# A change to a kernel

A Trainium2 kernel in raw Bass. Each change is traced through the code before it is run; then its result is given, and at the end why.

## The inputs

From the reference program:

~~~python
kernel_name = 'mk_xattn_ffn_d1_seqx_r8_5c5219'
~~~

The reference program's inputs, by name, type and shape:

~~~text
x: float32 [1, 1024, 128]
ctx_1024: float32 [1, 6404, 128]
mask_BxS2_bf1: bool [1, 6404]
L0_xattn_Wq: float32 [128, 1024]
L0_xattn_Wk: float32 [128, 256]
L0_xattn_Wv: float32 [128, 256]
L0_xattn_Wo: float32 [1024, 128]
L0_xattn_rel_pos_bias: float32 [16, 384]
L0_ffn_weight: float32 [128, 128]
L0_ffn_aux_weight1: float32 [128, 128]
L0_ffn_aux_weight2: float32 [128, 128]
L0_ffn_bias: float32 [128]
~~~

## The kernel

This version passes the check below. Parts that the changes do not touch are left out, as marked.

~~~python
from contextlib import ExitStack
import concourse.bass as bass
from concourse import mybir
ALU = mybir.AluOpType
ACT = mybir.ActivationFunctionType
AX = mybir.AxisListType
F32 = mybir.dt.float32
F32R = mybir.dt.float32r
BF16 = mybir.dt.bfloat16
F16 = mybir.dt.float16
I32 = mybir.dt.int32
U8 = mybir.dt.uint8
P = 128
ROWS = 1024
KEYS = 6404
# ... lines 16 to 18 left out
REP = HEADS // GROUPS
D = 64
CLIP = 383
ALL_TILES = -(-KEYS // 256) * 2
KEYS_PAD = ALL_TILES * P
PAD_TILES = ALL_TILES - KEYS // P
TILES = -(-KEYS // P)
KEY_ITEMS = ALL_TILES // 2
QUERY_ITEMS = ROWS // P * 2
RING = 4
SPARE_PARTS = 6
assert TILES * P % SPARE_PARTS == 0 and 2 * SPARE_PARTS <= QUERY_ITEMS
FIRST_TILES = 12
TABLE_TILES = (slice(0, FIRST_TILES), slice(FIRST_TILES, ALL_TILES))
VALUES_AT = {}
for _v in range(KEY_ITEMS):
    VALUES_AT.setdefault(1 + _v * (QUERY_ITEMS - 1) // KEY_ITEMS, []).append(_v)
UNIT = 512
HALVES = ROWS // UNIT
BLOCKS = UNIT // P
VCOLS = 2 * D + 1
ONES = 2 * D
MASKED = -1.0e9
PEN = float(2 ** 30)
ROW_NEGMAX_HI, ROW_PEN, ROW_NEGMAX_LO = 64, 65, 96
EPS = 1e-5
PIECE = 512
PIECES = -(-KEYS // PIECE)
SEEKS = BLOCKS * PIECES
LOAD = 2 * PIECE
LOADS = -(-KEYS // LOAD)
LOAD_TILES = LOAD // P
FIRST_PIECE = 3
A_BUFS = 3
S_BUFS = 3
P_BUFS = 6
STEPS = HALVES * TILES
assert STEPS % S_BUFS == 0 and STEPS % P_BUFS == 0
PAIRED = (range(12, 32), range(62, 84))
LAG = 5
def piece_width(c):
    return min(PIECE, KEYS - c * PIECE)
def any_near(low, keys, rows):
    return low + keys - 1 + rows - 1 > ROWS - 1 - CLIP and low < ROWS - 1 + CLIP
def near_pair(half, r, c):
    return any_near(c * PIECE + half * UNIT + r * P, piece_width(c), 2 * P)
BAND = [[t for t in range(TILES) if any_near(t * P + u * UNIT, P, UNIT)] for u in range(HALVES)]
BAND_PER_HEAD = sum(map(len, BAND))
PIECE_ORDER = [(FIRST_PIECE + c) % PIECES for c in range(PIECES)]
# ... lines 68 to 75 stand in the diff
QUIET = range(11, 20)
QUIET_PACE = 1.0
SEEK_AT = {}
_pace = [QUIET_PACE if j in QUIET else 1.0 for j in range(TILES)]
for _i in range(SEEKS):
# ... lines 81 to 87 stand in the diff
PE_STEPS = []
for _s in range(0, STEPS, 2):
    PE_STEPS += [(_s, _s + 1)] if any(_s in pairs for pairs in PAIRED) else [(_s,), (_s + 1,)]
ROW_PLACE = min(SEEK_AT[ROW_STEP - TILES])
ROUND_STEPS = (5, 7)
assert all(min(i for i in near) > max(SEEK_AT[ROUND_STEPS[-1] + 1]) for near in NEAR)
POOL_STEPS = [0, 2, 4, 6, 8, 50, 52, 54, 56]
LOW = []
for _s in range(0, STEPS, 2):
    LOW += [(_s, 1), (_s + 1, 1)] if _s in POOL_STEPS else [(_s, 2)]
LOW_DVE = [f for f, n in LOW if f not in POOL_STEPS]
FAR_STEP = SHIFT
def attention(nc, ins, out):
    outer = ExitStack()
    with outer:
        scr = {"k": nc.dram_tensor("k_scr", [2, GROUPS * D, KEYS_PAD], F32, kind="Internal").ap(),
               "q": nc.dram_tensor("q_scr", [2, HEADS * D, ROWS], F32, kind="Internal").ap(),
               "v": nc.dram_tensor("v_scr", [GROUPS, P, ALL_TILES * VCOLS], F16, kind="Internal").ap()}
        v_scale = outer.enter_context(nc.sbuf_tensor("v_scale", [P, 1], F32))
        keys = Keys(nc, outer)
        project(nc, ins, scr, v_scale, keys)
        attn = outer.enter_context(nc.sbuf_tensor("attn", [P, ROWS // P, HEADS * D], F32))
        den = outer.enter_context(nc.sbuf_tensor("den", [P, ROWS // P, HEADS], F32))
        attend(nc, ins, scr, v_scale, keys, attn, den)
        finish(nc, ins, attn, den, out)
class Keys:
    def __init__(self, nc, ctx):
        kcols = TILES * P
        self.hilo = ctx.enter_context(nc.sbuf_tensor("k_hilo", [P, kcols], F32R))
        self.high = ctx.enter_context(nc.sbuf_tensor("k_high", [P, kcols], F32R))
        self.seek = ctx.enter_context(nc.sbuf_tensor("k_seek", [P, kcols], F32R))
        self.s_seek = [ctx.enter_context(nc.semaphore(f"a_ks{c}")) for c in range(LOADS)]
        self.s_scores = [ctx.enter_context(nc.semaphore(f"a_k{c}")) for c in range(LOADS)]
    def cols(self, c):
        return slice(c * LOAD, min((c + 1) * LOAD, TILES * P))
    def load_seek(self, sp, scr, g, c):
        sp.dma_start(self.seek[0:D, self.cols(c)].bitcast(F32), scr["k"][0, bass.ds(g * D, D), self.cols(c)]
                     ).then_inc(self.s_seek[c], 16)
    def load_scores(self, sp, scr, g, c):
        for part, to in enumerate((self.hilo[0:D, self.cols(c)], self.hilo[D:P, self.cols(c)])):
            sp.dma_start(to.bitcast(F32), scr["k"][part, bass.ds(g * D, D), self.cols(c)]
                         ).then_inc(self.s_scores[c], 16)
        sp.dma_start(self.high[0:D, self.cols(c)].bitcast(F32), scr["k"][0, bass.ds(g * D, D), self.cols(c)]
                     ).then_inc(self.s_scores[c], 16)
def layer_norm(dve, act, x, xc, sq, st, s_dve, s_act, base_dve, base_act, factor, role):
    mean, var, sd, rs = (st[:, i, :] for i in range(4))
    wide = x.shape
    if role == "act":
        act.wait_ge(s_dve, base_dve + 6)
        act.activation(sd, var, ACT.Sqrt).then_inc(s_act, 1)
        return
    dve.tensor_reduce(mean, x, AX.X, ALU.add).then_inc(s_dve, 1)
# ... lines 140 to 142 left out
    dve.tensor_tensor(xc, x, mean.unsqueeze(2).to_broadcast(wide), ALU.add).then_inc(s_dve, 1)
# ... lines 144 to 146 left out
    dve.tensor_reduce(var, sq, AX.X, ALU.add).then_inc(s_dve, 1)
    dve.wait_ge(s_dve, base_dve + 5)
    dve.tensor_scalar(var, var, 1.0 / DM, EPS, ALU.mult, ALU.add).then_inc(s_dve, 1)
# ... lines 150 to 155 left out
def project(nc, ins, scr, v_scale, keys):
    with ExitStack() as ctx:
        def sb(name, shape, dt):
            return ctx.enter_context(nc.sbuf_tensor(name, shape, dt))
        def sem(name):
            return ctx.enter_context(nc.semaphore(name))
# ... lines 162 to 187 left out
        prod = ctx.enter_context(nc.psum_tensor("prod", [P, 2, 512], F32))
# ... lines 189 to 222 left out
        k_dst = scr["k"].rearrange("part (pair p) k -> part p pair k", p=P)
        q_dst = scr["q"].rearrange("part (pair p) k -> part p pair k", p=P)
        def after(eng, sem_, value):
            if not isinstance(value, int) or value > 0:
                eng.wait_ge(sem_, value)
        def through(eng, first, count, early, ahead=0, late=None):
# ... lines 229 to 234 left out
            start = first + RING + ahead
            loops = (first + count - start) // RING if count > QUERY_ITEMS else 0
            for n in range(first, start):
                step(n, n % RING, n // RING, with_late=n - ahead >= first)
            if loops:
                with eng.Fori(0, loops) as j:
                    for i in range(start, start + RING):
                        step(j * RING + i, i % RING, j + i // RING)
            for n in range(start + loops * RING, first + count + ahead):
                step(n, n % RING, n // RING, with_early=n < first + count)
        def with_values(early, ahead, late, value):
            for n in range(KEY_ITEMS, KEY_ITEMS + QUERY_ITEMS + ahead):
# ... lines 247 to 250 left out
                for v in VALUES_AT.get(n - KEY_ITEMS, []):
# ... lines 252 to 254 left out
        def _(sp):
            def load_context(n, place, v=None):
                tile = n if v is None else v
                sp.dma_start(ctxT[:, place, :], ins["ctxT"][:, bass.ds(tile * 2 * P, 2 * P)]
# ... lines 259 to 268 left out
            def load_late():
                for to, name in ((wq[:, :], "wq"), (wv[:, :], "wv"), (cos_q[:, :, :], "cos_q"),
                                 (sin_q[:, :, :], "sin_q"), (valid[:, :], "valid")):
                    sp.dma_start(to, ins[name]).then_inc(s_late, 16)
# ... lines 273 to 279 left out
            def key_item(n, place, turn):
# ... lines 281 to 290 left out
                store(n, place, lambda part: k_dst[part, :, :, bass.ds(n * 2 * P, 2 * P)])
            def queries(n, place, turn):
                r, half = divmod(n - KEY_ITEMS, 2)
                store(n, place, lambda part: q_dst[part, :, half * 4:(half + 1) * 4, r * P:(r + 1) * P])
            def values(n, place, turn):
# ... lines 296 to 301 left out
                sp.dma_start(scr["v"].rearrange("g p n -> p g n")[:, :, bass.ds(v * 2 * VCOLS, 2 * VCOLS)],
# ... lines 303 to 320 left out
        def _(pe):
            def project_keys(n, place, turn):
                pe.wait_ge(s_ctx[place], (turn + 1) * 16)
                after(pe, s_terms, n - 1)
# ... lines 325 to 328 left out
            def transpose_keys(n, place, turn):
                pe.wait_ge(s_rot, n + 1)
                after(pe, s_lo, n - 1)
                for pair in range(2):
                    for t in range(2):
                        mm = pe.transpose(turned[:, place % 2, (pair * 2 + t) * P:(pair * 2 + t + 1) * P],
                                          rot[:, place % 2, t * 256 + pair * P:t * 256 + (pair + 1) * P],
                                          ident[:, :])
                mm.then_inc(s_turn, 1)
            def project_queries(n, place, turn):
                r, half = divmod(n - KEY_ITEMS, 2)
# ... lines 340 to 342 left out
            def transpose_queries(n, place, turn):
                pe.wait_ge(s_rot, n + 1)
                pe.wait_ge(s_lo, n - 1)
                for pair in range(4):
                    cols = slice(pair * P, (pair + 1) * P)
                    mm = pe.transpose(turned[:, place % 2, cols], rot[:, place % 2, cols], ident[:, :])
                mm.then_inc(s_turn, 1)
            def project_values(n, place, turn):
# ... lines 351 to 353 left out
                after(pe, s_vl, n - KEY_ITEMS - 1)
# ... lines 355 to 370 left out
        def _(dve):
            def terms(n, place, shape, cos, sin):
                dve.wait_ge(s_proj, n + 1)
                after(dve, s_rot, n - 1)
# ... lines 375 to 378 left out
                src, to = view(prod[:, place % 2, :]), view(t_sin[:, place % 2, :])
# ... lines 380 to 382 left out
                for a, b in ((0, 1), (1, 0)):
                    at = lead + (slice(a * D // 2, (a + 1) * D // 2),)
                    other = lead + (slice(b * D // 2, (b + 1) * D // 2),)
                    mm = dve.tensor_tensor(to[at], src[other], sin[at].to_broadcast(half), ALU.mult)
# ... lines 387 to 398 left out
            def key_terms(n, place, turn):
                if isinstance(n, int) and 2 * n in (0, FIRST_TILES - 2):
                    mask_tables(min(n, 1))
                tiles = bass.ds(n * 2, 2)
# ... lines 403 to 406 left out
                dve.tensor_reduce(fresh[:, place:place + 1], ctxT[:, place, :], AX.X, ALU.max,
# ... lines 408 to 410 left out
            def query_terms(n, place, turn):
                r, half = divmod(n - KEY_ITEMS, 2)
# ... lines 413 to 439 left out
            dve.tensor_reduce(bound[:, 0:1], largest[:, :], AX.X, ALU.max).then_inc(s_bnd, 1)
            dve.tensor_reduce(bound[:, 1:2], wv[:, :], AX.X, ALU.max, apply_absolute_value=True
# ... lines 442 to 454 left out
            dve.tensor_scalar(wv[:, :], wv[:, :], v_scale[:, :], None, ALU.mult).then_inc(s_bnd, 1)
            with_values(query_terms, 2, low, value_low)
        @block.scalar
        def _(act):
            def high(n, place, turn):
                act.wait_ge(s_turn, n + 1)
                after(act, s_out[place], turn * 32)
                act.activation(parts[:, place, 0, :], turned[:, place % 2, :], ACT.Copy).then_inc(s_hi, 1)
            def value_high(n, place, turn):
                v = n - KEY_ITEMS
                act.wait_ge(s_v, v + 1)
                before = turn - KEY_ITEMS // RING - (place < KEY_ITEMS % RING)
                after(act, s_vout[place], before * 16)
                src = v_ps[:, place % 2, :].rearrange("p (t g n) -> p g t n", t=2, n=D)
                act.activation(vst[:, place, :, :, 0:D], src, ACT.Copy).then_inc(s_vh, 1)
            def spare_rows(n, place, turn):
                part = n - KEY_ITEMS
                if part < 2 * SPARE_PARTS:
                    to, cols = (keys.seek, keys.high)[part // SPARE_PARTS], TILES * P // SPARE_PARTS
                    cols = slice(part % SPARE_PARTS * cols, (part % SPARE_PARTS + 1) * cols)
                    act.activation(to[D:P, cols], mask_row[D:P, cols], ACT.Identity, scale=row_const[D:P, 0:1],
                                   bias=row_const[D:P, 1:2])
            layer_norm(None, act, x[:, :, :], xc[:, :, :], sq[:, :, :], st, s_ln, s_sqrt, 0, 0, 1.0, "act")
            through(act, 0, KEY_ITEMS, high)
            act.wait_ge(s_spare, 32)
            with_values(spare_rows, 2, high, value_high)
        @block.gpsimd
        def _(pool):
            def rotate(n, place, turn):
                pool.wait_ge(s_terms, n + 1)
                after(pool, s_turn, n - 1)
                pool.tensor_tensor(rot[:, place % 2, :], t_cos[:, place % 2, :], t_sin[:, place % 2, :], ALU.add
                                   ).then_inc(s_rot, 1)
            pool.memset(vst[:, :, :, :, ONES], 1.0).then_inc(s_ones, 1)
            through(pool, 0, KEY_ITEMS, rotate)
            through(pool, KEY_ITEMS, QUERY_ITEMS, rotate)
            pool.wait_ge(s_late, 16 * 5)
            last = (2 * KEY_ITEMS - 1) % RING
            pool.wait_ge(s_vout[last], 16 * ((KEY_ITEMS - 1) // RING))
            for g in range(GROUPS):
                mm = pool.tensor_copy(vst[:, last, g, :, ONES], valid[:, :])
            mm.then_inc(s_ones, 1)
def attend(nc, ins, scr, v_scale, keys, attn, den):
    with ExitStack() as ctx:
        def sb(name, shape, dt):
            return ctx.enter_context(nc.sbuf_tensor(name, shape, dt))
        def sem(name):
            return ctx.enter_context(nc.semaphore(name))
        k_hilo, k_high, k_seek = keys.hilo, keys.high, keys.seek
# ... lines 504 to 510 stand in the diff
        prob = sb("prob", [P, P_BUFS, UNIT], F32)
# ... lines 512 to 518 stand in the diff
        row_const = sb("row_const", [P, 3], F32)
        mask_col = sb("mask_col", [P, ALL_TILES], U8)
        keep = sb("keep", [P, TILES], F32)
        drop = sb("drop", [P, TILES], F32)
        last_bias = sb("last_bias", [P, HEADS], F32)
        far = sb("far", [P, HALVES, TILES], F32)
        far_one = sb("far_one", [P, HALVES], F32)
        o_sb = sb("o_sb", [P, HALVES, BLOCKS, VCOLS], F32)
        s_ps = ctx.enter_context(nc.psum_tensor("s_ps", [P, S_BUFS, 512], F32))
        a_ps = ctx.enter_context(nc.psum_tensor("a_ps", [P, A_BUFS, 512], F32))
        o_ps = ctx.enter_context(nc.psum_tensor("o_ps", [P, 2, 512], F32))
        s_c = sem("a_c")
        s_set = sem("a_set")
        s_val = [sem(f"a_val{c}") for c in range(LOADS)]
        s_qs = [sem("a_qs0"), sem("a_qs1")]
        s_q = [sem("a_q0"), sem("a_q1")]
        s_tab_b = sem("a_tab_b")
        s_one = sem("a_one")
        s_far = sem("a_far")
# ... lines 538 to 544 stand in the diff
        s_max = sem("a_max")
        s_sc = sem("a_sc")
        s_band = sem("a_band")
        s_exp = sem("a_exp")
        s_lo = sem("a_lo")
        s_plo = sem("a_plo")
        s_pv = sem("a_pv")
        s_o = sem("a_o")
        s_osum = sem("a_osum")
        prob_hi = prob[:, :, :].bitcast(BF16).rearrange("p s (n two) -> p s n two", two=2)
        def after(eng, sem_, value):
            if not isinstance(value, int) or value > 0:
                eng.wait_ge(sem_, value)
        def half_of(s):
            return s // TILES, s % TILES
        def ahead(h, s):
            return (h, s + LAG) if s + LAG < STEPS else (h + 1, s + LAG - STEPS)
# ... lines 562 to 573 stand in the diff
            def load_seek_keys(g, loads, searched=None):
                for c in loads:
                    if searched is not None:
                        used = max(i for i, k in enumerate(PIECE_ORDER) if k // 2 == c) + 1
                        sp.wait_ge(s_seek, searched + 2 * used)
                    keys.load_seek(sp, scr, g, c)
            def load_keys(g, before):
                for c in range(LOADS):
                    lo, hi = c * LOAD_TILES, min((c + 1) * LOAD_TILES, TILES)
                    if before is not None:
                        sp.wait_ge(s_sc, before + hi)
                    keys.load_scores(sp, scr, g, c)
                    if before is not None:
                        sp.wait_ge(s_pv, before + hi)
                    sp.dma_start(values[:, lo:hi, :],
                                 scr["v"][g, :, lo * VCOLS:hi * VCOLS].rearrange("p (t n) -> p t n", n=VCOLS)
                                 ).then_inc(s_val[c], 16)
            def query(h, part, u):
                return scr["q"][part, bass.ds(h * D, D), u * UNIT:(u + 1) * UNIT]
            def load_seek(h, u):
                sp.dma_start(q_seek[0:D, u, :].bitcast(F32), query(h, 0, u)).then_inc(s_qs[u], 16)
            def load_query(h, u):
                sp.dma_start(q_hihi[0:D, u, :].bitcast(F32), query(h, 0, u)).then_inc(s_q[u], 16)
                sp.dma_start(q_hihi[D:P, u, :].bitcast(F32), query(h, 0, u)).then_inc(s_q[u], 16)
                sp.dma_start(q_low[0:D, u, :].bitcast(F32), query(h, 1, u)).then_inc(s_q[u], 16)
            def load_table(h, b):
                sp.dma_start(table[:, b, :], ins["bias_rows"](h)).then_inc(s_tab, 16)
            def load_head(h, new_group):
                sp.wait_ge(s_seek, (h * 2 - 1) * SEEKS)
                load_seek(h, 0)
                sp.wait_ge(s_pv, (h - 1) * STEPS + 1)
                load_table(h, h % 2)
                if new_group is not None:
                    load_seek_keys(new_group, LOAD_ORDER[:-1], h * 2 * SEEKS - 2 * PIECES)
                sp.wait_ge(s_seek, h * 2 * SEEKS)
                load_seek(h, 1)
                if new_group is not None:
                    load_seek_keys(new_group, LOAD_ORDER[-1:])
                sp.wait_ge(s_sc, h * STEPS - TILES)
                load_query(h, 0)
                if new_group is not None:
                    load_keys(new_group, h * STEPS - TILES)
                sp.wait_ge(s_sc, h * STEPS)
                load_query(h, 1)
            sp.dma_start(row_const[:, :], ins["row_const"]).then_inc(s_c, 16)
            load_seek(0, 0)
            sp.dma_start(ident[:, :], ins["ident"]).then_inc(s_c, 16)
            sp.dma_start(mask_col[:, :], ins["mask_col"]).then_inc(s_c, 16)
            sp.dma_start(last_bias[:, :], ins["last_bias"].to_broadcast([P, HEADS])).then_inc(s_c, 16)
            load_table(0, 0)
            load_query(0, 0)
            load_seek(0, 1)
            load_keys(0, None)
            load_query(0, 1)
            with sp.Fori(0, GROUPS - 1) as g:
                with sp.Fori(1, REP) as r:
                    load_head(g * REP + r, None)
                load_head(g * REP + REP, g + 1)
            with sp.Fori(HEADS - REP + 1, HEADS) as h:
                load_head(h, None)
        def first_search(seek):
            for j in range(TILES):
                seek(0, 0, j)
            for j in range(SHIFT):
                seek(0, 0, TILES + j)
                seek(0, 1, j)
        def through_heads(eng, slot):
            for s in range(TURN):
                slot(0, s, True)
            with eng.Fori(0, HEADS - 1) as h:
                for s in range(TURN, STEPS):
                    slot(h, s, True)
                for s in range(TURN):
                    slot(h + 1, s, True)
            for s in range(TURN, STEPS):
                slot(HEADS - 1, s, False)
        def searched(h, s, more):
            x = s + SHIFT
            units = [(h, 0, x + TILES), (h, 1, x)]
            if more:
                units += [(h + 1, 0, x - TILES), (h + 1, 1, x - 2 * TILES)]
            return [(h2, u, j) for h2, u, j in units if 0 <= j < TILES + SHIFT]
        @block.tensor
        def _(pe):
            def seek(h, u, j, groups, followed=True):
                last = (h, 0) if u else (h - 1, 1)
                first_unit = isinstance(h, int) and h == 0 and u == 0
                for i in SEEK_AT.get(j, []):
                    r, c = ORDER[i]
                    if i == 0:
                        pe.wait_ge(s_qs[u], (h + 1) * 16)
                    if u == 0 and i < 2 * PIECES and i % 2 == 0 and c // 2 not in {
                            k // 2 for k in PIECE_ORDER[:i // 2]}:
                        pe.wait_ge(s_ks[c // 2], groups * 16)
                    if i >= A_BUFS and i != ROW_PLACE + 2:
                        read(pe, h, u, i - A_BUFS if i > ROW_PLACE + 2 or i < ROW_PLACE else i - A_BUFS + 1)
                    elif first_unit and i == ROW_PLACE + 2:
                        read(pe, h, u, ROW_PLACE - A_BUFS)
                    elif i == ROW_PLACE + 2:
                        pe.wait_ge(s_max, unit(h, u))
                    elif not first_unit:
                        read(pe, *last, SEEKS - 1 if i else SEEKS - 2)
                    w = piece_width(c)
                    pe.matmul(a_ps[:, bank(i), 0:w], q_seek[:, u, r * P:(r + 1) * P],
                              k_seek[:, c * PIECE:c * PIECE + w], start=True, stop=True).then_inc(s_seek, 1)
                if j == ROW_STEP:
                    pe.wait_ge(s_after, (unit(h, u) + 1) * AFTER_STEPS)
                    if followed:
                        read(pe, *((h + 1, 0) if u else (h, 1)), ROW_PLACE - A_BUFS)
                    for r in range(BLOCKS):
                        mm = pe.matmul(a_ps[:, ROW_PLACE % A_BUFS, r * P:(r + 1) * P], negmax[:, r, :], ident_r[:, :],
                                       start=True, stop=True)
                    mm.then_inc(s_row, 1)
            def scores(h, s):
                u, t = half_of(s)
                if t == 0:
                    pe.wait_ge(s_q[u], (h + 1) * 48)
                    pe.wait_ge(s_max, unit(h, u) + 1)
                after(pe, s_exp, h * STEPS + s - S_BUFS + 1)
                cols = slice(t * P, (t + 1) * P)
                pe.matmul(s_ps[:, s % S_BUFS, :], k_hilo[:, cols], q_hihi[:, u, :], start=True, stop=False)
                pe.matmul(s_ps[:, s % S_BUFS, :], k_high[:, cols], q_low[:, u, :], start=False, stop=True
                          ).then_inc(s_sc, 1)
            def products(h, s, groups):
                u, t = half_of(s)
                if s in POOL_STEPS:
                    pe.wait_ge(s_plo, h * len(POOL_STEPS) + POOL_STEPS.index(s) + 1)
                elif s in LOW_DVE:
                    pe.wait_ge(s_lo, h * len(LOW_DVE) + LOW_DVE.index(s) + 1)
                if t == 0:
                    after(pe, s_o, unit(h, u))
                if u == 0 and t % LOAD_TILES == 0:
                    pe.wait_ge(s_val[t // LOAD_TILES], groups * 16)
                for r in range(BLOCKS):
                    rows = slice(r * P, (r + 1) * P)
                    acc = o_ps[:, r // 2, (r % 2) * VCOLS:(r % 2 + 1) * VCOLS]
                    pe.matmul(acc, prob_hi[:, s % P_BUFS, rows, 1], values[:, t, :],
                              start=(t == 0 and r % 2 == 0), stop=False, skip_group_check=True)
                    mm = pe.matmul(acc, prob_lo[:, s % P_BUFS, rows], values[:, t, :],
                                   start=False, stop=(t == TILES - 1), skip_group_check=True)
                mm.then_inc(s_pv, 1)
            def slots(h, both, more, groups, next_groups):
                for s in both:
                    h2, s2 = ahead(h, s)
                    if s + LAG < STEPS or more:
                        u, t = half_of(s2)
                        if u == 0 and t % LOAD_TILES == 0:
                            pe.wait_ge(s_k[t // LOAD_TILES], (groups if s + LAG < STEPS else next_groups) * 48)
                        scores(h2, s2)
                for s in both:
                    for h2, u, j in searched(h, s, more):
                        seek(h2, u, j, next_groups, more or j < ROW_STEP)
                for s in both:
                    products(h, s, groups)
            def turn(h, more, groups, next_groups, after_next):
                for steps in PE_STEPS:
                    if steps[0] >= TURN:
                        slots(h, steps, more, groups, next_groups)
# ... lines 732 to 738 stand in the diff
                scores(0, s)
            for steps in PE_STEPS:
                if steps[0] < TURN:
                    slots(0, steps, True, 1, 1)
            with pe.Fori(0, GROUPS - 1) as g:
                with pe.Fori(0, REP - 1) as r:
                    turn(g * REP + r, True, g + 1, g + 1, g + 1)
                turn(g * REP + (REP - 1), True, g + 1, g + 2, g + 2)
            with pe.Fori(HEADS - REP, HEADS - 1) as h:
                turn(h, True, GROUPS, GROUPS, GROUPS)
            turn(HEADS - 1, False, GROUPS, GROUPS, GROUPS)
        @block.scalar
# ... lines 751 to 756 stand in the diff
                    if c == FIRST_PIECE:
                        to = best[:, u, r, :]
# ... lines 759 to 766 stand in the diff
                    act.activation(q_low[D:P, u, :], a_ps[D:P, ROW_PLACE % A_BUFS, :], ACT.Copy).then_inc(s_max, 1)
            def exponentials(h, s):
                u, t = half_of(s)
                if t == 0:
                    act.wait_ge(s_far, unit(h, u) + 1)
                if t in BAND[u]:
                    done = len(BAND[0]) * u + BAND[u].index(t) + 1
                    act.wait_ge(s_band, h * BAND_PER_HEAD + done)
                    bias = drop[:, t:t + 1]
                else:
                    act.wait_ge(s_sc, h * STEPS + s + 1)
                    bias = far[:, u, t:t + 1]
                after(act, s_pv, h * STEPS + s - P_BUFS + 1)
                act.activation(prob[:, s % P_BUFS, :], s_ps[:, s % S_BUFS, :], ACT.Exp, bias=bias
                               ).then_inc(s_exp, 1)
            def take_sums(h, u):
                act.wait_ge(s_pv, h * STEPS + (u + 1) * TILES)
                act.wait_ge(s_osum, unit(h, u) * 2 + 1)
                act.activation(o_sb[:, u, :, :].rearrange("p (a b) n -> p a (b n)", b=2),
                               o_ps[:, :, 0:2 * VCOLS], ACT.Copy).then_inc(s_o, 1)
            def slot(h, s, more):
                if s in (TILES - 1, STEPS - 1):
                    take_sums(h, s // TILES)
                if s + LAG < STEPS or more:
# ... lines 791 to 834 stand in the diff
                                      ).then_inc(s_after, 1)
                if j == TILES:
                    fold(0)
                if j == TILES + 1:
                    fold(1)
                    fold(2)
# ... lines 841 to 855 stand in the diff
            def seek(h, u, j):
                if j == 0:
                    after(dve, s_after, (unit(h, u) - 1) * AFTER_STEPS)
                    dve.wait_ge(s_tab, (h + 1) * 16)
                    of_head = last_bias[:, bass.ds(h, 1)]
                    dve.tensor_tensor(far_one[:, u:u + 1], of_head, of_head, ALU.max).then_inc(s_one, 1)
                    dve.wait_ge(s_one, unit(h, u) + 1)
# ... lines 863 to 869 stand in the diff
                if j == FAR_STEP:
                    dve.scalar_tensor_tensor(out=far[:, u, :], in0=keep[:, :], scalar=far_one[:, u:u + 1],
# ... lines 872 to 877 stand in the diff
                if t in BAND[u]:
                    dve.wait_ge(s_sc, h * STEPS + s + 1)
                    dve.scalar_tensor_tensor(
                        out=s_ps[:, s % S_BUFS, :], in0=bias_of(h, t * P + u * UNIT, UNIT),
                        scalar=keep[:, t:t + 1], in1=s_ps[:, s % S_BUFS, :], op0=ALU.mult, op1=ALU.add
                    ).then_inc(s_band, 1)
            def low_parts(h, s):
                for first, n in LOW:
                    if first + n - 1 == s and first not in POOL_STEPS:
                        bufs = slice(first % P_BUFS, first % P_BUFS + n)
                        dve.wait_ge(s_exp, h * STEPS + s + 1)
                        dve.tensor_tensor(prob_lo[:, bufs, :], prob[:, bufs, :], prob_hi[:, bufs, :, 1],
                                          ALU.subtract).then_inc(s_lo, 1)
            def slot(h, s, more):
                if s + LAG < STEPS or more:
                    near_bias(*ahead(h, s))
                if s + LAG - 1 < STEPS or more:
                    low_parts(*ahead(h, s - 1))
                for search in searched(h, s, more):
                    seek(*search)
            dve.memset(prob[:, 0:HALVES, :], 0.0).then_inc(s_set, 1)
            dve.wait_ge(s_c, 16 * 4)
            dve.tensor_copy(ident_r[:, :], ident[:, :]).then_inc(s_set, 1)
            dve.tensor_copy(keep[:, :], mask_col[:, 0:TILES]).then_inc(s_set, 1)
# ... lines 902 to 910 stand in the diff
                if s < LAG - 1:
                    low_parts(0, s)
            through_heads(dve, slot)
        @block.gpsimd
        def _(pool):
            def take_output(h, u):
                pool.wait_ge(s_o, unit(h, u) + 1)
                blocks = slice(u * BLOCKS, (u + 1) * BLOCKS)
                pool.tensor_tensor(attn[:, blocks, bass.ds(h * D, D)], o_sb[:, u, :, 0:D], o_sb[:, u, :, D:2 * D],
                                   ALU.add).then_inc(s_osum, 1)
                pool.tensor_tensor(den[:, blocks, bass.ds(h, 1)], o_sb[:, u, :, ONES:ONES + 1],
                                   v_scale[:, :].unsqueeze(1).to_broadcast([P, BLOCKS, 1]), ALU.mult
                                   ).then_inc(s_osum, 1)
            def low_part(h, s):
                if s in POOL_STEPS:
                    pool.wait_ge(s_exp, h * STEPS + s + 1)
                    pool.tensor_tensor(prob_lo[:, s % P_BUFS, :], prob[:, s % P_BUFS, :],
                                       prob_hi[:, s % P_BUFS, :, 1], ALU.subtract).then_inc(s_plo, 1)
            def slot(h, s, more):
                if s + LAG < STEPS or more:
                    low_part(*ahead(h, s))
                if s == TILES + 3:
                    take_output(h, 0)
                if s == 3 and not (isinstance(h, int) and h == 0):
                    take_output(h - 1, 1)
            pool.memset(den[:, :, :], 0.0).then_inc(s_osum, 1)
            for s in range(LAG):
                low_part(0, s)
            through_heads(pool, slot)
            take_output(HEADS - 1, 1)
def finish(nc, ins, attn, den, out):
    with ExitStack() as ctx:
        def sb(name, shape, dt):
            return ctx.enter_context(nc.sbuf_tensor(name, shape, dt))
        def sem(name):
            return ctx.enter_context(nc.semaphore(name))
        NB = ROWS // P
        NE = HEADS * D // P
        x = sb("fx", [P, NB, DM], F32)
        x1 = sb("x1", [P, NB, DM], F32)
        xc = sb("fxc", [P, NB, DM], F32)
        sq = sb("fsq", [P, NB, DM], F32)
        st = sb("fst", [P, 4, NB], F32)
        res = sb("res", [P, NB, DM], F32)
        ident = sb("fident", [P, P], F32)
        wo = sb("wo", [P, NE, DM], F32)
        w = sb("w", [DM, 3, DM], F32)
        bias = sb("bias", [DM, 1], F32)
        attnT = sb("attnT", [P, 2, ROWS], F32)
# ... lines 960 to 981 left out
        def normalise(eng, e, done):
            cols = attn[:, :, e * P:(e + 1) * P].rearrange("p r (h n) -> p r h n", h=2)
            eng.tensor_tensor(cols, cols, den[:, :, 2 * e:2 * e + 2].unsqueeze(3).to_broadcast([P, NB, 2, D]),
# ... lines 985 to 1046 left out
        def _(dve):
# ... lines 1048 to 1061 left out
            for half in range(2):
                dve.wait_ge(s_tr, 2 * NE + half + 1)
                rows = slice(half * 4, half * 4 + 4)
                dve.tensor_tensor(x1[:, rows, :], tr[:, half, :].rearrange("p (q n) -> p q n", q=4), x[:, rows, :],
                                  ALU.add).then_inc(s_x1, 1)
# ... lines 1067 to 1075 left out
            for half in range(2):
                dve.wait_ge(s_tr, 2 * NE + 4 + half + 1)
                rows = slice(half * 4, half * 4 + 4)
                dve.tensor_tensor(res[:, rows, :], tr[:, half, :].rearrange("p (q n) -> p q n", q=4),
                                  x1[:, rows, :], ALU.add).then_inc(s_res, 1)
# ... lines 1081 to 1092 left out
def build(nc, aps):
    ins = dict(aps)
    ext = aps["bias_ext"]
    def bias_rows(h):
        row = ext[bass.ds(h, 1), 0:TABLE]
        return overlapped(row)
    def overlapped(row):
        return bass.AP(row.tensor, row.offset, [[1, P], [1, TABLE]])
    ins["bias_rows"] = bias_rows
    attention(nc, ins, aps["out"])
def kernel(x, ctx_1024, mask_BxS2_bf1, L0_xattn_Wq, L0_xattn_Wk, L0_xattn_Wv, L0_xattn_Wo,
# ... lines 1104 to 1121 left out
    ext = np.abs(np.arange(TABLE + P) - (ROWS - 1)).clip(0, CLIP)
# ... lines 1123 to 1147 left out
~~~

## The check

Each version is built for the chip and then run in the instruction-level simulator with its race detector on. The run must end, and the outputs must be finite and agree with the reference within bounds. A version can fail by a data race, a semaphore race, a deadlock, NaN or inf, wrong values, a read of memory that it has not written, or a refusal by the build. The simulator fills memory that was never written with NaN and refuses most reads of bytes that still belong to an earlier tile.

## Change 1, to the kernel above

~~~diff
--- before.py
+++ after.py
@@ -68,8 +68,14 @@
 LOAD_ORDER = list(dict.fromkeys(c // 2 for c in PIECE_ORDER))
 ORDER = [(pair * 2 + b, c) for pair in range(BLOCKS // 2) for c in PIECE_ORDER for b in range(2)]
 NEAR = [[i for i, (r, c) in enumerate(ORDER) if i % 2 and near_pair(u, r - 1, c)] for u in range(HALVES)]
-NEAR_PER_HEAD = sum(map(len, NEAR))
-JOINS = BLOCKS // 2 * (PIECES - 1)
+NEAR_PIECES = [[k for i in near for k in (i - 1, i)] for near in NEAR]
+FAR_PIECES = [[i for i in range(SEEKS) if i not in near] for near in NEAR_PIECES]
+NEAR_PER_HEAD = sum(map(len, NEAR_PIECES))
+FAR_PER_HEAD = sum(map(len, FAR_PIECES))
+PAIRS = [[i for i in range(1, SEEKS, 2) if i not in near and ORDER[i][1] != FIRST_PIECE] for near in NEAR]
+PAIRS_PER_HEAD = sum(map(len, PAIRS))
+NEAR_MOST = max(len(near) for near in NEAR) // 2
+LEAST = -3.0e38
 TABLE = max([t * P + u * UNIT + UNIT for u in range(HALVES) for t in BAND[u]]
             + [ORDER[i][1] * PIECE + ORDER[i][0] * P + u * UNIT + PIECE for u in range(HALVES) for i in NEAR[u]])
 SHIFT = 15
@@ -81,7 +87,7 @@
     _step = next(j for j in range(TILES) if sum(_pace[:j + 1]) > _i * sum(_pace) / SEEKS)
     SEEK_AT.setdefault(_step, []).append(_i)
 FOLDS = 3
-AFTER_STEPS = FOLDS + 4
+AFTER_STEPS = FOLDS + 6
 ROW_STEP = TILES + 7
 TURN = TILES - SHIFT
 assert STEPS % 2 == 0 and TURN % 2 == 0
@@ -504,7 +510,9 @@
         s_ks, s_k = keys.s_seek, keys.s_scores
         values = sb("values", [P, TILES, VCOLS], F16)
         table = sb("table", [P, 2, TABLE], F32)
-        table_b = sb("table_b", [P, 2, TABLE], BF16)
+        table_b = sb("table_b", [P, TABLE], BF16)
+        near_sum = sb("near_sum", [P, 2, PIECE], BF16)
+        near_top = sb("near_top", [P, HALVES, BLOCKS, NEAR_MOST], F32)
         q_hihi = sb("q_hihi", [P, HALVES, UNIT], F32R)
         q_low = sb("q_low", [P, HALVES, UNIT], F32R)
         q_seek = sb("q_seek", [P, HALVES, UNIT], F32R)
@@ -512,7 +520,7 @@
         prob_lo = sb("prob_lo", [P, P_BUFS, UNIT], BF16)
         seen = sb("seen", [P, 2, 2, PIECE], BF16)
         best = sb("best", [P, HALVES, BLOCKS, PIECE], BF16)
-        top = sb("top", [P, 2, BLOCKS], F32)
+        top = sb("top", [P, 3, BLOCKS], F32)
         negmax = sb("negmax", [P, BLOCKS, P], F32R)
         ident = sb("aident", [P, P], F32)
         ident_r = sb("ident_r", [P, P], F32R)
@@ -538,7 +546,7 @@
         s_tab = sem("a_tab")
         s_seek = sem("a_seek")
         s_copy = sem("a_copy")
-        s_add = sem("a_add")
+        s_near = sem("a_near")
         s_best = sem("a_best")
         s_after = sem("a_after")
         s_row = sem("a_row")
@@ -562,12 +570,18 @@
         def unit(h, u):
             return h * 2 + u
         def read(eng, h, u, i):
-            eng.wait_ge(s_copy, unit(h, u) * SEEKS + i + 1)
+            if i in NEAR_PIECES[u]:
+                eng.wait_ge(s_near, h * NEAR_PER_HEAD + u * len(NEAR_PIECES[0]) + NEAR_PIECES[u].index(i) + 1)
+            else:
+                eng.wait_ge(s_copy, far_before(h, u) + FAR_PIECES[u].index(i) + 1)
+        def far_before(h, u):
+            return h * FAR_PER_HEAD + u * len(FAR_PIECES[0])
+        def pairs_before(h, u):
+            return h * PAIRS_PER_HEAD + u * len(PAIRS[0])
         def bank(i):
             return (i if i < ROW_PLACE else i + 1) % A_BUFS
-        def pair_of(i):
-            pair, place = divmod(i // 2, PIECES)
-            return pair * (PIECES - 1) + place - 1
+        def pair_of(u, i):
+            return PAIRS[u].index(i | 1)
         block = ctx.enter_context(nc.Block())
         @block.sync
         def _(sp):
@@ -732,7 +746,7 @@
                 for steps in PE_STEPS:
                     if steps[0] < TURN and more:
                         slots(h + 1, steps, True, next_groups, after_next)
-            pe.wait_ge(s_set, 6)
+            pe.wait_ge(s_set, 7)
             first_search(lambda h, u, j: seek(h, u, j, 1))
             pe.wait_ge(s_k[0], 48)
             for s in range(LAG):
@@ -751,6 +765,8 @@
         def _(act):
             def seek(h, u, j):
                 for i in SEEK_AT.get(j, []):
+                    if i in NEAR_PIECES[u]:
+                        continue
                     r, c = ORDER[i]
                     act.wait_ge(s_seek, unit(h, u) * SEEKS + i + 1)
                     w = piece_width(c)
@@ -759,8 +775,8 @@
                         if i < 2:
                             after(act, s_after, (unit(h, u) - 1) * AFTER_STEPS)
                     else:
-                        to = seen[:, pair_of(i) % 2, i % 2, 0:w]
-                        after(act, s_best, unit(h, u) * JOINS + pair_of(i) - 1)
+                        to = seen[:, (u * len(PAIRS[0]) + pair_of(u, i)) % 2, i % 2, 0:w]
+                        after(act, s_best, pairs_before(h, u) + pair_of(u, i) - 1)
                     act.activation(to, a_ps[:, bank(i), 0:w], ACT.Copy).then_inc(s_copy, 1)
                 if j == ROW_STEP + 1:
                     act.wait_ge(s_row, unit(h, u) + 1)
@@ -791,44 +807,41 @@
                     exponentials(*ahead(h, s))
                 for search in searched(h, s, more):
                     seek(*search)
-            act.wait_ge(s_set, 6)
+            act.wait_ge(s_set, 7)
             first_search(seek)
             for s in range(LAG):
                 exponentials(0, s)
             through_heads(act, slot)
         @block.vector
         def _(dve):
-            def near_bias_of(h, first, w):
-                row = table_b[:, bass.ds(h % 2, 1), first:first + w]
-                return bass.AP(row.tensor, row.offset, [row.ap[0], [P, 2], [1, w]])
             def bias_of(h, first, w):
                 return table[:, bass.ds(h % 2, 1), first:first + w].rearrange("p o n -> p (o n)")
+            def take_near(h, u, i):
+                r, c = ORDER[i]
+                first, w = c * PIECE + u * UNIT + r * P, piece_width(c)
+                place = NEAR_PIECES[u].index(i)
+                dve.wait_ge(s_seek, unit(h, u) * SEEKS + i + 1)
+                after(dve, s_near, h * NEAR_PER_HEAD + u * len(NEAR_PIECES[0]) + place - 1)
+                dve.tensor_tensor_reduce(near_sum[:, place % 2, 0:w], a_ps[:, bank(i), 0:w], table_b[:, first:first + w],
+                                         1.0, LEAST, ALU.add, ALU.max, near_top[:, u, r, c:c + 1]).then_inc(s_near, 1)
             def take_best(h, u, i):
                 r, c = ORDER[i - 1]
-                if i % 2 == 0:
+                if i % 2 == 0 or c == FIRST_PIECE or i in NEAR[u]:
                     return
                 w = piece_width(c)
                 best_of = best[:, u, r:r + 2, 0:w]
-                new = best_of if c == FIRST_PIECE else seen[:, pair_of(i) % 2, :, 0:w]
+                new = seen[:, (u * len(PAIRS[0]) + pair_of(u, i)) % 2, :, 0:w]
                 read(dve, h, u, i)
-                if i in NEAR[u]:
-                    dve.tensor_tensor(new, new, near_bias_of(h, c * PIECE + u * UNIT + r * P, w), ALU.add
-                                      ).then_inc(s_add, 1)
-                if c == FIRST_PIECE:
-                    return
                 if c == PIECE_ORDER[1]:
                     read(dve, h, u, i - 2)
-                if i in NEAR[u] or i - 2 in NEAR[u]:
-                    last = max(k for k in NEAR[u] if k <= i)
-                    dve.wait_ge(s_add, h * NEAR_PER_HEAD + u * len(NEAR[0]) + NEAR[u].index(last) + 1)
-                after(dve, s_best, unit(h, u) * JOINS + pair_of(i))
+                after(dve, s_best, pairs_before(h, u) + pair_of(u, i))
                 dve.tensor_tensor(best_of, best_of, new, ALU.max).then_inc(s_best, 1)
             def after_search(h, u, j):
                 n = unit(h, u) * AFTER_STEPS
                 def fold(i):
                     w = PIECE >> (i + 1)
                     if i == 0:
-                        dve.wait_ge(s_best, (unit(h, u) + 1) * JOINS)
+                        dve.wait_ge(s_best, pairs_before(h, u) + len(PAIRS[u]))
                     else:
                         dve.wait_ge(s_after, n + i)
                     dve.tensor_tensor(best[:, u, :, 0:w], best[:, u, :, 0:w], best[:, u, :, w:2 * w], ALU.max
@@ -841,15 +854,19 @@
                     dve.wait_ge(s_after, n + FOLDS)
                     dve.tensor_reduce(top[:, 0, :], best[:, u, :, 0:PIECE >> FOLDS], AX.X, ALU.max
                                       ).then_inc(s_after, 1)
+                    dve.wait_ge(s_near, h * NEAR_PER_HEAD + u * len(NEAR_PIECES[0]) + len(NEAR_PIECES[u]))
+                    dve.tensor_reduce(top[:, 2, :], near_top[:, u, :, :], AX.X, ALU.max).then_inc(s_after, 1)
                 if j == TILES + 2:
-                    dve.wait_ge(s_after, n + FOLDS + 1)
+                    dve.wait_ge(s_after, n + FOLDS + 2)
+                    dve.tensor_tensor(top[:, 0, :], top[:, 0, :], top[:, 2, :], ALU.max).then_inc(s_after, 1)
+                    dve.wait_ge(s_after, n + FOLDS + 3)
                     dve.tensor_scalar(top[:, 1, :], top[:, 0, :], far_one[:, u:u + 1], MASKED, ALU.add, ALU.max
                                       ).then_inc(s_after, 1)
-                    dve.wait_ge(s_after, n + FOLDS + 2)
+                    dve.wait_ge(s_after, n + FOLDS + 4)
                     after(dve, s_row, unit(h, u))
                     dve.tensor_scalar(negmax[:, :, ROW_NEGMAX_HI], top[:, 1, :], -1.0, None, ALU.mult
                                       ).then_inc(s_after, 1)
-                    dve.wait_ge(s_after, n + FOLDS + 3)
+                    dve.wait_ge(s_after, n + FOLDS + 5)
                     dve.scalar_tensor_tensor(out=negmax[:, :, ROW_NEGMAX_LO], in0=top[:, 1, :], scalar=-1.0,
                                              in1=negmax[:, :, ROW_NEGMAX_HI].bitcast(F32),
                                              op0=ALU.mult, op1=ALU.subtract).then_inc(s_after, 1)
@@ -863,7 +880,8 @@
                 if u == 0 and j in ROUND_STEPS:
                     part = ROUND_STEPS.index(j)
                     cols = slice(part * TABLE // 2, (part + 1) * TABLE // 2)
-                    dve.tensor_scalar(table_b[:, bass.ds(h % 2, 1), cols], table[:, bass.ds(h % 2, 1), cols],
+                    after(dve, s_near, h * NEAR_PER_HEAD)
+                    dve.tensor_scalar(table_b[:, cols], table[:, bass.ds(h % 2, 1), cols].rearrange("p o n -> p (o n)"),
                                       far_one[:, 0:1], None, ALU.subtract).then_inc(s_tab_b, 1)
                 if u == 0 and j == ROUND_STEPS[-1] + 1:
                     dve.wait_ge(s_tab_b, h * 2 + 2)
@@ -872,6 +890,9 @@
                                              in1=drop[:, :], op0=ALU.mult, op1=ALU.add).then_inc(s_far, 1)
                 for i in SEEK_AT.get(j - 1, []):
                     take_best(h, u, i)
+                for i in SEEK_AT.get(j, []):
+                    if i in NEAR_PIECES[u]:
+                        take_near(h, u, i)
                 after_search(h, u, j)
             def near_bias(h, s):
                 u, t = half_of(s)
@@ -902,9 +923,10 @@
             dve.wait_ge(s_set, 3)
             dve.tensor_scalar(q_seek[D:P, :, :], prob[D:P, 0:HALVES, :], row_const[D:P, 2:3], None, ALU.add
                               ).then_inc(s_set, 1)
+            dve.memset(near_top[:, :, :, :], LEAST).then_inc(s_set, 1)
             dve.tensor_copy(negmax[:, :, :], prob[:, 0, :].rearrange("p (r n) -> p r n", n=P)).then_inc(s_set, 1)
             dve.tensor_scalar(drop[:, :], keep[:, :], -MASKED, MASKED, ALU.mult, ALU.add).then_inc(s_set, 1)
-            dve.wait_ge(s_set, 6)
+            dve.wait_ge(s_set, 7)
             first_search(seek)
             for s in range(LAG):
                 near_bias(0, s)
~~~

### Trace

1. The hunks in order.
- Constants: NEAR_PIECES, FAR_PIECES, PAIRS, LEAST; JOINS goes.
- AFTER_STEPS goes from FOLDS + 4 to FOLDS + 6.
- `table_b` loses its head buffer; `near_sum` and `near_top` are new; `top` gets a third row.
- `s_add` becomes `s_near`.
- `read` chooses `s_near` or `s_copy`; `pair_of` takes `u`.
- The `s_set` waits go from 6 to 7.
- ScalarE skips near pieces; `seen` and `s_best` are numbered by PAIRS.
- VectorE reads near pieces straight from `a_ps` in `take_near`; `take_best` skips them; `after_search` folds in `near_top`.
- The rounding of `table_b` gets a wait; one memset is added.

2. Numbers. PIECES = 13, SEEKS = 52, TILES = 51, STEPS = 102. `near_pair` reduces to low < 1406, so u=0 has c in 0..2 for r = 0 and 2, and u=1 has c in 0..1. PIECE_ORDER is 3..12, 0, 1, 2. NEAR_PIECES[0] = 20..25 and 46..51 (12). NEAR_PIECES[1] = 20..23 and 46..49 (8). Far counts are 40 and 44. PAIRS has 18 and 20. With QUIET_PACE 1.0, SEEK_AT[0] = [0, 1] and SEEK_AT[j] = [j+1]; ROW_PLACE = 8.

3. Does `s_set` reach 7? The increments are prob memset, ident_r, keep, q_seek, near_top, negmax, drop: seven. The VectorE's own `dve.wait_ge(s_set, 7)` puts the memset of `near_top` before the first `take_near`. For u=1 column c=2 is never written by a search and holds LEAST, which is finite and loses every max.

4. Bounds of `table_b[:, first:first + w]`. Largest cases: u=0, c=2, r=3 gives 1024 + 384 + 512 = 1920; u=1, c=1, r=3 also gives 1920. TABLE covers NEAR's odd entries, which include both, so 1920 fits. `near_top` c reaches 2 and NEAR_MOST = 6 // 2 = 3. SBUF: `table_b` drops 3840 bytes, while `near_sum` adds 2048, `near_top` 96 and `top` 16; the total falls.

5. Operands of `tensor_tensor_reduce`: one input in PSUM, one in SBUF, outputs in SBUF, accumulation target F32. The Trainium skill's PSUM page allows one PSUM tensor input on VectorE, so that rule holds. The Trainium skill does not say how this builder call orders its arguments; the call reads consistently as scale, initial value, two operations and accumulator.

6. Is `table_b` safe with a single buffer? Rounding for head h is at j = 5 and 7 of (h, 0), after `after(dve, s_near, h * NEAR_PER_HEAD)`, so all 20 reads of the earlier head are complete. The first near read, i=20 at j=19, comes after `dve.wait_ge(s_tab_b, h * 2 + 2)` at j=8. Closed.

7. `near_sum` slots: place p waits for base + p - 1, so place p - 2 is done; 12 and 8 are even, so parity carries over units. `seen`: index (u*18 + k) % 2, 38 pairs per head, ScalarE waits for k - 1 joins, so join k - 2 on that slot is done. VectorE's join waits through `read` for the odd piece, and far copies are in order on ScalarE, so the even one is covered as well. The fold waits for `pairs_before(h, u) + len(PAIRS[u])`; the last join, i=51 of u=1, is issued at j=51, before the fold in the same call.

8. `s_after`: three folds, two reduces, one max, `top[:, 1]`, two negmax writes: nine, equal to FOLDS + 6. The waits n+5, n+6, n+7, n+8 each cover the producer of their inputs. `near_top` of unit (h, u) is overwritten only a head later, beyond those waits.

9. The banks. `bank(i)` is i % 3 below 8 and (i+1) % 3 from 8; the row uses bank 2. Within a unit, piece i waits for the reader of i - 3, near or far: i=23 waits `s_near` for 20, i=26 of u=0 waits `s_near` for 23. i=8 and 9 wait for 6 and 7. i=10 waits for `s_max`; the row itself waits for piece 5. Those close.

10. Unit boundary: `read(pe, *last, SEEKS - 1 if i else SEEKS - 2)`. So i=0 waits for 50, while i=1 and i=2 both wait for 51. Banks: 50 is on 51 % 3 = 0, 51 on 1, 49 on 50 % 3 = 2. Piece i=2 goes to bank 2, so it needs the reader of 49. Formerly one counter on in-order ScalarE made "51 copied" imply "49 copied". Is that still so?
- From (h, 0) to (h, 1): 49, 50 and 51 are all near, all on `s_near`, incremented by VectorE in order. Waiting for 51 covers 49.
- From (h, 1) to (h+1, 0): 49 is near (46..49), but 50 and 51 (c=2) are far. The wait for 51 becomes `s_copy` >= far_before(h, 1) + 44, a ScalarE count. Nothing in it speaks of `take_near` on 49, which runs on VectorE.

11. Does another wait on TensorE cover it? Piece 51 of (h, 1) waits for the reader of 48, `s_near` place 6 of u=1; piece 49 is place 7. The next wait for `s_near` by TensorE on this path is later: the row's `read` of piece 5 is far, and i=23 of (h+1, 0) comes far on. For i=2, j=1, so x = 52 and s = 37. The key load wait `s_ks[2]` hangs on the sync queue, gated by `s_seek` only.

12. Through `s_lo`? `take_near` for 49 is at j=48, so in VectorE slot s=33, after that slot's `low_parts`. Those compute steps 36 and 37 (slot 33 handles step 37). TensorE at slot 37 has run `products` up to 36, needing just that low part, issued before the near read. Steps 38 and 39 are lowered in VectorE slot 35, but TensorE waits for them in products(38), after the seek. Slot 37 is outside PAIRED, so no later product comes first.

13. Through ScalarE? Its copy of 51 waits for `s_best` at pairs_before + 18, joins through c=11 of the second row pair, issued before slot 33. The exponentials up to step 39 that scores(42) needs are outside BAND[0] (t up to 10), so they wait for `s_sc` and old products rather than VectorE's slot 33. No chain reaches the near read of 49.

14. So the matmul i=2 of (h+1, 0) writes bank 2 while VectorE's read of piece 49 of (h, 1) may be unfinished. The Trainium skill's PSUM page says such accesses are not arbitrated by the chip and must be guarded by semaphore per bank and quadrant. The pair first occurs for h=0 into head 1 and repeats at every head.

15. Deadlock: VectorE at slot s waits for seeks that TensorE issues in slot s, after scores needing exponentials about three steps old; TensorE's near waits point at earlier pieces. No cycle appears.

16. Weighing: the missing edge in steps 10 to 14 exists on every schedule, since no semaphore path carries it. Actual timing might leave the values right, but the ordering is absent for a race detector. The remaining doubt is the unseen signature of step 5 as a build refusal. The forecast is a data race on `a_ps` bank 2 between the next head's third search matmul and `take_near` on piece 49.

Verdict before the run: it fails with a data race (chance of passing: 6 in 100).

### Result

The version failed with a data race.

~~~text
PsumBankConflict: PSUM bank conflict (core 0): PE WRITE(a_ps) and the earlier DVE READ(a_ps) both use PSUM bank 5, partitions 0-31, and nothing orders them: the earlier instruction is DVE instruction #380 and engine PE is only synchronized with DVE instructions through #379.
Prior Instruction I-11350 : DVE TENSOR_TENSOR_REDUCE_ADD_MAX wait:S[a_near]>=18 out=[dt.bfloat16@near_sum_set+512:[[1024, 128], [1, 512]], dt.float32@near_top_set+22:[[24, 128], [1, 1]]] in=[dt.float32@a_ps_set+1024:[[1536, 128], [1, 512]], dt.bfloat16@table_b_set+1408:[[1920, 128], [1, 512]], -300000000000000000000000000000000000000, 1] isa_opcode=174 verify=True op_name=TENSOR_TENSOR_REDUCE_ADD_MAX rd1_en=True subdim=0 shape=CustomDveShape.TTSS imm2=0.0 row=1 perf_max=0 stateful=False 
Current Instruction I-2668 :  PE Matmult wait:S[a_copy]>=R[PE_tmp_2644] out=[dt.float32@a_ps_set+1024:[[1536, 128], [1, 512]]] in=[dt.float32r@k_seek_set+2048:[[6528, 128], [1, 512]], dt.float32r@q_seek_set:[[1024, 128], [1, 128]]] start_tensor_calc=True stop_tensor_calc=True tile_size=(128, 128) tile_position=(0, 0)  update:S[a_seek]++1
~~~

## Trying a fix

Step 10 found it. The DVE read with `a_near` >= 18, offsets 1408 and 22, is piece 49 of unit (0, 1). The PE write with `k_seek` offset 2048 is `i=2`, waiting on `a_copy`. That matmul has to wait for the reader of piece 49.

~~~diff
--- before.py
+++ after.py
@@ -687,5 +687,5 @@
                         pe.wait_ge(s_max, unit(h, u))
                     elif not first_unit:
-                        read(pe, *last, SEEKS - 1 if i else SEEKS - 2)
+                        read(pe, *last, SEEKS - A_BUFS + (i + 1) % A_BUFS)
                     w = piece_width(c)
                     pe.matmul(a_ps[:, bank(i), 0:w], q_seek[:, u, r * P:(r + 1) * P],
~~~

Pieces 0, 1 and 2 now wait for the readers of 50, 51 and 49, the last users of banks 0, 1 and 2, on whichever semaphore each reader raises. Piece 49 is read four slots before `i=2`, so no cycle should arise. Every other bank reuse already names its own reader. What remains is a hidden fault in later heads, or wrong values from the fused add and maximum, whose result the first run never reached. Chance of passing: 88 in 100.

The patched version passed the check.

The run confirms that the race on bank 2 is gone, that no deadlock follows and that the fused add and maximum give values within bounds; the patched version was not run on a chip. The patch cures the fault by making piece 2 wait for the last reader of its own bank. It gives up no part of the change. One other reuse does not name its own reader, though it is ordered: the row of the last unit, where `followed` is false, follows piece 49 on bank 2 and waits only for `s_after`, which VectorE raises in full only after its wait for all near reads of that unit.

## Why change 1 failed

The rule is that of the Trainium skill's PSUM page: TensorE's write and VectorE's read of one bank and quadrant need a semaphore between them. Before the change `read` used one counter, `s_copy`, raised by in-order ScalarE, so a wait for piece 51 implied piece 49. A chip is exposed too: the hardware does not arbitrate, and colliding reads mostly return wrong data. Whether the two overlap in time there is not run.

The trace in hindsight. Steps 10 to 14 decided it, and they hold: they name the bank, the two pieces and the wait that lacks the edge. One clause of step 11 is too narrow: the sync queue also passes `sp.wait_ge(s_pv, (h - 1) * STEPS + 1)` in `load_head` before it loads the search keys, so `s_seek` is not its only gate. That count needs only the first product of the earlier head, long before the read of piece 49, so the conclusion stands. Step 12 also fits "only synchronized with DVE instructions through #379": in VectorE's slot 33 the low parts of steps 36 and 37 come directly before the near read, so #379 is likely that subtraction.

Step 5 rested on a guess about the argument order of `tensor_tensor_reduce`; the build accepted it, and the printed operands and ADD_MAX agree with the reading. The deadlock question of step 15 is settled in the simulator by the patched version, which ran to its end and passed.

To carry over. When some readers of a rotating PSUM bank move to another engine with its own semaphore, recheck each wait that named a later reader and relied on one engine's order to cover an earlier one, above all at the wrap between units.
